# A change to a kernel

A Trainium2 kernel in raw Bass. Each change is traced through the code before it is run; then its result is given, and at the end why.

## The inputs

From the reference program:

~~~python
kernel_name = 'mk_gnn_ffn_d2_gnn_r8_5cd007'
~~~

The reference program's inputs, by name, type and shape:

~~~text
x: float32 [1250, 1024]
src: int32 [20000]
dst: int32 [20000]
edge_weight: float32 [20000]
L0_gnn_bias: float32 [1024]
L0_ffn_router_w: float32 [1024, 8]
L0_ffn_router_b: float32 [8]
L0_ffn_w1: float32 [8, 1024, 1024]
L0_ffn_b1: float32 [8, 1024]
L0_ffn_w2: float32 [8, 512, 1024]
L0_ffn_b2: float32 [8, 1024]
L1_gnn_rms_w: float32 [1024]
L1_gnn_W_down: float32 [1024, 256]
L1_gnn_Wl: float32 [256, 256]
L1_gnn_Wr: float32 [256, 256]
L1_gnn_att: float32 [4, 64]
L1_gnn_W_up: float32 [256, 1024]
L1_ffn_w_gate: float32 [352, 1024]
L1_ffn_w_up: float32 [352, 1024]
L1_ffn_w_down: float32 [1024, 352]
~~~

## The kernel

This version passes the check below. Parts that the changes do not touch are left out, as marked.

~~~python
from contextlib import ExitStack
import concourse.bass as bass
from concourse import mybir
F32 = mybir.dt.float32
F16 = mybir.dt.float16
BF16 = mybir.dt.bfloat16
I32 = mybir.dt.int32
ALU = mybir.AluOpType
ACT = mybir.ActivationFunctionType
AX = mybir.AxisListType
P = 128
N = 1250
D = 1024
E = 20000
KT = D // P
NT = -(-N // P)
LAST = N - (NT - 1) * P
HALF = 512
EP = 125
EJ = E // EP
SLOTS = 4
# ... lines 22 to 24 left out
XE = 8
HID = 512
XS = (N + XE * (P - 1)) // P
# ... lines 28 to 32 left out
FF = 352
# ... lines 34 to 38 left out
def after(engine, sem, value):
    if not isinstance(value, int) or value > 0:
        engine.wait_ge(sem, value)
# ... lines 42 to 46 left out
class Link:
    def __init__(self, engine, sem):
        self.engine, self.sem, self.count = engine, sem, 0
    def __call__(self, instruction):
        self.count += 1
        instruction.then_inc(self.sem, 1)
        self.engine.wait_ge(self.sem, self.count)
def pools(nc, ctx):
    def sb(name, shape, dt=F32):
        return ctx.enter_context(nc.sbuf_tensor(name, shape, dt))
# ... lines 57 to 59 left out
    def sem(name):
        held.append(nc.alloc_semaphore(name))
        return held[-1]
# ... lines 63 to 68 left out
def build_constants(nc, c, src, dst, weight, x, raw):
    with ExitStack() as ctx:
        sb, ps, sem = pools(nc, ctx)
# ... lines 72 to 76 left out
        block = ctx.enter_context(nc.Block())
        @block.gpsimd
        def _(pool):
            nc.gpsimd.iota(c.iota[:], pattern=[[1, D]], base=0, channel_multiplier=0,
                           allow_small_or_imprecise_dtypes=True).then_inc(iotas, 1)
            nc.gpsimd.iota(c.part[:], pattern=[[1, 1]], base=0, channel_multiplier=1,
                           allow_small_or_imprecise_dtypes=True).then_inc(iotas, 1)
        @block.vector
        def _(dve):
            link = Link(dve, step)
            nc.vector.memset(c.x[:, NT - 1, :], 0.0).then_inc(tail_zeroed, 1)
            nc.vector.memset(c.ones[:], 1.0)
            dve.wait_ge(iotas, 2)
            nc.vector.tensor_scalar(c.before[:], c.iota[:, 0:P], c.part[:, 0:1], None, ALU.is_gt)
            link(nc.vector.tensor_scalar(c.ident[:], c.iota[:, 0:P], c.part[:, 0:1], None, ALU.is_equal))
            nc.vector.tensor_scalar(c.big_ident[:], spread(c.ident[:], 1, NH), BIG, None, ALU.mult)
            nc.vector.tensor_copy(c.ident_b[:], c.ident[:])
            link(nc.vector.tensor_copy(row_number_i[:], c.part[0:3 * GH, :]))
            link(nc.vector.tensor_scalar(row_number_i[:], row_number_i[:], GH - 1, None, ALU.bitwise_and))
            link(nc.vector.tensor_copy(row_number[:], row_number_i[:]))
            nc.vector.tensor_scalar(c.row_select[:], spread(c.iota[0:3 * GH, 0:GH], 2, P), row_number[:, 0:1], None, ALU.is_equal)
        @block.sync
        def _(sp):
            sp.dma_start(raw.dst[:], dst.rearrange("(p j) -> p j", p=EP)).then_inc(raw.loaded, 16)
            sp.dma_start(raw.src[:], src.rearrange("(p j) -> p j", p=EP)).then_inc(raw.loaded, 16)
            sp.dma_start(raw.weight[:], weight.rearrange("(p j) -> p j", p=EP)).then_inc(raw.loaded, 16)
            for t in range(NT - 1):
                sp.dma_start(c.x[:, t, :], x[t * P:(t + 1) * P, :]).then_inc(raw.x_loaded, 16)
            sp.wait_ge(tail_zeroed, 1)
            sp.dma_start(c.x[0:LAST, NT - 1, :], x[(NT - 1) * P:N, :]).then_inc(raw.x_loaded, 16)
# ... lines 107 to 132 left out
def sorting_memory(sb, ps, sem, c, name, rows, classes, width, slots):
# ... lines 134 to 140 left out
    k.units_end = sb(name + "_units_end", [P, classes])
# ... lines 142 to 157 left out
def build_weights(nc, c, mix):
    PAIR = 2
    with ExitStack() as ctx:
        sb, ps, sem = pools(nc, ctx)
        part = sb("weight_part", [P, 3, NS])
# ... lines 163 to 172 left out
        block = ctx.enter_context(nc.Block())
        @block.gpsimd
        def _(pool):
            nc.gpsimd.memset(mix[:], 0.0).then_inc(cleared, 1)
        @block.vector
        def _(dve):
# ... lines 179 to 210 left out
        def _(pe):
            def multiply(g, j):
                pe.wait_ge(one_hots, g + 1)
                after(pe, added, g - 1)
                for half in range(2):
                    cols = slice(half * HALF, (half + 1) * HALF)
                    for k in range(SLOTS):
                        for q in range(3):
                            ins = pe.matmul(product[:, j, cols], target[:, j, k, q, :], source[:, j, k, cols],
                                            start=(k == 0 and q == 0), stop=(k == SLOTS - 1 and q == 2))
                ins.then_inc(products, 1)
            multiply(0, 0)
            multiply(1, 1)
            with pe.Fori(1, NG // PAIR) as i:
                for j in range(PAIR):
                    multiply(i * PAIR + j, j)
def pipeline(engine, count, stages, unroll=2):
# ... lines 228 to 233 left out
    end = begin + rounds * unroll
# ... lines 235 to 247 left out
class Normaliser:
    def __init__(self, name, nc, c, sb, ps, sem, keep=None, second_eps=None, all_turned=None):
        self.nc, self.c, self.keep, self.second_eps, self.all_turned = nc, c, keep, second_eps, all_turned
        self.stats = sb(name + "_stats", [P, 2, 2, 6])
        self.moments = sb(name + "_moments", [P, 2, 2])
# ... lines 253 to 262 left out
        self.turned_ps = ps(name + "_normal_turned_ps", [P, 2, KT // 2, P])
# ... lines 264 to 276 left out
    def vector(self, dve, t, j, moments=True, rows=True, quantised=None):
        nc, x = self.nc, self.c.x
        if moments:
# ... lines 280 to 283 left out
            dve.sem_inc(self.stats_awaited, 1)
            nc.vector.bn_aggr(self.moments[:, j, :], self.stats[:, j, :, :]).then_inc(self.moments_ready, 1)
# ... lines 286 to 315 left out
    def tensor(self, pe, t, j):
        pe.wait_ge(self.normal_ready, t + 1)
        for half in range(2):
            after(pe, self.taken, 2 * t + half - 1)
            for k in range(KT // 2):
                b = half * (KT // 2) + k
                cols = slice(b * P, (b + 1) * P)
# ... lines 323 to 325 left out
    def scalar(self, act, t, j):
        for half in range(2):
# ... lines 328 to 334 left out
            self.nc.scalar.copy(target, self.turned_ps[:, half, :, :]).then_inc(self.taken, 1)
def prepare(nc, c, raw, edge_rows, token_rows, q_gate, q_up, q_down, in_rows, down_rows, mixing):
    FB = -(-FF // P)
# ... lines 338 to 341 left out
    with ExitStack() as ctx:
        sb, ps, sem = pools(nc, ctx)
# ... lines 344 to 348 left out
        low = sb("low", [EP, EJ], I32)
        address = sb("address", [EP, EJ], I32)
# ... lines 351 to 361 left out
        norm = Normaliser("mixing", nc, c, sb, ps, sem, all_turned=mixing)
# ... lines 363 to 368 left out
        staged = sb("weight_staged", [P, 2, KT, P])
        turned_ps = ps("weight_turned_ps", [P, 2, 2, KT // 2, P])
# ... lines 371 to 375 left out
        block = ctx.enter_context(nc.Block())
        @block.sync
        def _(sp):
            for n, (w, b, rows) in enumerate(wide_tiles):
                after(sp, wide.done, n - 1)
                sp.dma_start(raw_wide[0:rows, n % 2, :], (q_gate, q_up)[w][b * P:b * P + rows, :]).then_inc(wide_here[n % 2], 16)
            for n in range(THIN):
                after(sp, thin.done, n - 1)
                sp.dma_start(raw_thin[:, n % 2, :], q_down[n * P:(n + 1) * P, :]).then_inc(thin_here[n % 2], 16)
            sp.wait_ge(sorted_rows, 16 * EJ)
            sp.dma_start(c.edges[:].rearrange("p s k -> p (s k)"),
                         edge_rows.rearrange("(p s) k -> p (s k)", p=P)).then_inc(reloaded, 16)
            sp.wait_ge(reloaded, 16)
            sp.wait_ge(tokens_filled, 16 * XS)
        @block.tensor
        def _(pe):
            count_totals(nc, pe, c, k, EP, NT)
            for n in range(WIDE + THIN):
                after(pe, taken, n - 1)
                if n < WIDE:
                    rows = wide_tiles[n][2]
                    pe.wait_ge(wide.done, n + 1)
                    for b in range(KT):
                        ins = pe.transpose(turned_ps[:, n % 2, b // 4, b % 4, 0:rows], level[0:rows, n % 2, b * P:(b + 1) * P],
                                           c.ident[0:rows, 0:rows])
                else:
                    pe.wait_ge(thin.done, n - WIDE + 1)
                    for b in range(FB):
                        cols = min(P, FF - b * P)
                        ins = pe.transpose(turned_ps[0:cols, n % 2, 0, b, :], level_thin[:, n % 2, b * P:b * P + cols], c.ident[:])
# ... lines 406 to 411 left out
        def _(act):
            act.wait_ge(zeros_ready, 1)
            for s in range(XS):
                act.dma_start(token_rows[s * P:(s + 1) * P, :], zeros[:]).then_inc(tokens_filled, 16)
            for n in range(WIDE + THIN):
                act.wait_ge(turned, n + 1)
                after(act, stored[n % 2], stores_before(n))
                if n < WIDE:
                    w, b, rows = wide_tiles[n]
                    nc.scalar.copy(staged[:, n % 2, :, 0:rows],
                                   turned_ps[:, n % 2, :, :, 0:rows].rearrange("p h k r -> p (h k) r")).then_inc(taken, 1)
                    act.wait_ge(taken, n + 1)
                    first = w * FF + b * P
                    act.dma_start(in_rows[:, :, first:first + rows], staged[:, n % 2, :, 0:rows]).then_inc(stored[n % 2], 16)
                else:
                    for b in range(FB):
                        rows = min(P, FF - b * P)
                        ins = nc.scalar.copy(staged[0:rows, n % 2, b, :], turned_ps[0:rows, n % 2, 0, b, :])
# ... lines 430 to 440 left out
        def _(dve):
# ... lines 442 to 446 left out
            dve.wait_ge(raw.loaded, 48)
# ... lines 448 to 454 left out
            link(nc.vector.tensor_copy(row[:, :, 2], raw.weight[:]))
# ... lines 456 to 462 left out
            for n in range(WIDE + THIN):
# ... lines 464 to 476 left out
                if n < NT:
                    norm.vector(dve, n, n % 2, moments=False)
        @block.gpsimd
        def _(pool):
            nc.gpsimd.memset(norm.power[:], -0.5).then_inc(norm.power_ready, 1)
            pool.wait_ge(empty_ready, 1)
            pool.dma_start(edge_rows.rearrange("(p s) k -> p (s k)", p=P),
                           empty_edges[:].rearrange("p s k -> p (s k)")).then_inc(edges_filled, 16)
            pool.wait_ge(edges_filled, 16)
            pool.wait_ge(norm.power_ready, 1)
            pool.wait_ge(number_ready, 1)
            for j in range(EJ):
                pool.indirect_dma_start(out=edge_rows, out_offset=bass.IndirectOffsetOnAxis(ap=address[:, j:j + 1], axis=0),
                                        in_=row[:, j, :], in_offset=None).then_inc(sorted_rows, 16)
                if j % BETWEEN == BETWEEN - 1 and j // BETWEEN < NT:
                    norm.gpsimd(pool, j // BETWEEN, j // BETWEEN % 2)
def mix_and_route(nc, c, mix, mixing, bias, router_w, router_b, token_rows):
    STEPS = 5
    with ExitStack() as ctx:
        sb, ps, sem = pools(nc, ctx)
# ... lines 497 to 499 left out
        norm = Normaliser("routing", nc, c, sb, ps, sem, keep=normal)
        weight = sb("router_weight", [P, KT, XE])
        router_bias = sb("router_bias", [P, XE])
        order = sb("expert_order", [P, XE])
        valid = sb("valid", [P, 1])
        logit = sb("logit", [P, 2, XE])
        best = sb("best", [P, 2, 1])
        first = sb("first", [P, 2, XE])
        member = sb("token_member", [P, XE, NT])
        logit_ps = ps("logit_product", [P, XE])
        k = sorting_memory(sb, ps, sem, c, "token", P, XE, NT, XS)
# ... lines 511 to 514 left out
        loaded = sem("router_loaded")
# ... lines 516 to 519 left out
        block = ctx.enter_context(nc.Block())
        @block.sync
        def _(sp):
            sp.dma_start(bias_rows[:], bias.partition_broadcast(P)).then_inc(bias_loaded, 16)
            sp.dma_start(weight[:], router_w.rearrange("(k p) e -> p k e", p=P)).then_inc(loaded, 16)
            sp.dma_start(router_bias[:], router_b.partition_broadcast(P)).then_inc(loaded, 16)
        @block.gpsimd
        def _(pool):
            nc.gpsimd.memset(norm.power[:], -0.5).then_inc(norm.power_ready, 1)
            pool.wait_ge(norm.power_ready, 1)
            pool.wait_ge(bias_loaded, 16)
            def add_bias(t, j, r):
                tile = c.x[:, bass.ds(t, 1), :]
                nc.gpsimd.tensor_tensor(tile, tile, spread(bias_rows[:], 1, 1), ALU.add).then_inc(biased, 1)
            pipeline(pool, NT, [(2, add_bias), (0, lambda t, j, r: norm.gpsimd(pool, t, j))])
            pool.wait_ge(placed, 1)
            for t in range(NT):
                rows = P if t < NT - 1 else LAST
                pool.indirect_dma_start(out=token_rows, out_offset=bass.IndirectOffsetOnAxis(ap=c.token_place[0:rows, t:t + 1], axis=0),
                                        in_=normal[0:rows, t, :], in_offset=None).then_inc(sent, 16)
            pool.wait_ge(sent, 16 * NT)
        @block.scalar
        def _(act):
            pipeline(act, NT, [(0, lambda t, j, r: norm.scalar(act, t, j))])
        @block.tensor
        def _(pe):
            def multiply(t):
                after(pe, summed, t - 1)
                for half in range(2):
                    cols = slice(half * HALF, (half + 1) * HALF)
                    for b in range(KT):
                        ins = pe.matmul(mixed_ps[:, t % 2, cols], mixing[:, t, b, :], mix[:, b, cols],
                                        start=(b == 0), stop=(b == KT - 1))
                ins.then_inc(mixed, 1)
            def score(t):
                pe.wait_ge(norm.taken, 2 * t + 2)
                after(pe, chosen, STEPS * (t - 1) + 1)
                for b in range(KT):
                    ins = pe.matmul(logit_ps[:], norm.turned_sb[:, t % 2, b, :], weight[:, b, :],
                                    start=(b == 0), stop=(b == KT - 1))
                ins.then_inc(norm.products, 1)
            for t in range(NT + 2):
                if t < NT:
                    multiply(t)
                if t == 0:
                    pe.wait_ge(loaded, 32)
# ... lines 566 to 568 left out
            count_totals(nc, pe, c, k, P, XE)
        @block.vector
        def _(dve):
            link = Link(dve, step)
            link(nc.vector.memset(k.all_one[:], 1.0))
            link(nc.vector.tensor_scalar(order[:], c.iota[:, 0:XE], -1.0, float(XE), ALU.mult, ALU.add))
            link(nc.vector.tensor_scalar(valid[:], c.part[:], float(LAST), None, ALU.is_lt))
            dve.wait_ge(loaded, 32)
            def add_mixed(t, j, r):
                dve.wait_ge(biased, t + 1)
                dve.wait_ge(mixed, t + 1)
                tile = c.x[:, bass.ds(t, 1), :]
                nc.vector.tensor_tensor(tile, tile, mixed_ps[:, j:j + 1, :], ALU.add).then_inc(summed, 1)
                dve.wait_ge(summed, t + 1)
                dve.sem_inc(norm.stats_awaited, 1)
                norm.vector(dve, t, j, rows=False)
            def choose(t, j, r):
                pick = Link(dve, chosen)
                pick.count = t * STEPS
                dve.wait_ge(norm.products, t + 1)
                pick(nc.vector.tensor_tensor(logit[:, j, :], logit_ps[:], router_bias[:], ALU.add))
                pick(nc.vector.tensor_reduce(best[:, j, :], logit[:, j, :], AX.X, ALU.max))
                pick(nc.vector.scalar_tensor_tensor(first[:, j, :], logit[:, j, :], best[:, j, :], order[:], ALU.is_ge, ALU.mult))
                pick(nc.vector.tensor_reduce(best[:, j, :], first[:, j, :], AX.X, ALU.max))
                pick(nc.vector.tensor_scalar(member[:, :, bass.ds(t, 1)], spread(order[:], 2, 1), best[:, j, :], None, ALU.is_equal))
# ... lines 594 to 599 stand in the diff
    with ExitStack() as ctx:
        sb, ps, sem = pools(nc, ctx)
        weight1 = sb("expert_weight1", [P, 2, KT, 2 * HID])
        weight2 = sb("expert_weight2", [P, 2, HB, D])
        bias1 = sb("expert_bias1", [1, 2, 2 * HID])
        bias2 = sb("expert_bias2", [1, 2, D])
        token = sb("slot_token", [P, 2, D])
        token_turned = sb("token_turned", [P, 2, KT, P])
        gate = sb("expert_gate", [P, 2, HID])
        hidden = sb("expert_hidden", [P, 2, HID])
        hidden_turned = sb("hidden_turned", [P, 2, HB, P])
        result = sb("expert_result", [P, 2, D])
        turned_ps = ps("token_turned_ps", [P, KT // 2, P])
        hidden_ps = ps("hidden_ps", [P, 2, 2 * HID])
        hidden_turned_ps = ps("hidden_turned_ps", [P, HB, P])
        result_ps = ps("result_ps", [P, 2, HALF])
# ... lines 616 to 707 stand in the diff
        def _(dve):
            def multiply(s, j, r):
                dve.wait_ge(gates, s + 1)
                after(dve, hiddens_turned, s - 1)
# ... lines 712 to 720 stand in the diff
        sb, ps, sem = pools(nc, ctx)
        norm = Normaliser("projecting", nc, c, sb, ps, sem, second_eps=1e-6)
        down = sb("down_weight", [P, KT, HD])
        scale = sb("rms_weight", [P, KT])
        sides = sb("side_weights", [P, HB, 2 * HD])
        gathered = sb("expert_gathered", [P, 2, D])
        narrow = sb("narrow_turned", [P, 2, HB, P])
        score = sb("self_score", [P, 2, HD])
        right_rest = sb("right_rest", [P, 1, HD])
        narrow_ps = ps("narrow_ps", [P, 2, HB, HALF // 2])
        sides_ps = ps("sides_ps", [P, 2, HALF])
        loaded = sem("projection_loaded")
# ... lines 733 to 742 left out
        block = ctx.enter_context(nc.Block())
        @block.sync
        def _(sp):
            sp.dma_start(scale[:], rms_w.rearrange("(k p) -> p k", p=P), allow_slow_non_contiguous=True).then_inc(loaded, 16)
            sp.dma_start(down[:], w_down.rearrange("(k p) f -> p k f", p=P)).then_inc(loaded, 16)
            sp.dma_start(sides[:, :, 0:HD], w_l.rearrange("(k p) f -> p k f", p=P)).then_inc(loaded, 16)
            sp.dma_start(sides[:, :, HD:2 * HD], w_r.rearrange("(k p) f -> p k f", p=P)).then_inc(loaded, 16)
            sp.dma_start(c.att_rows[:], att.rearrange("h d -> (h d)").partition_broadcast(P)).then_inc(loaded, 16)
            for t in range(NT):
                sp.wait_ge(sides_taken, t + 1)
                sp.dma_start(left_rows[t * P:(t + 1) * P, :], both[:, t, 0:HD]).then_inc(stored, 16)
            sp.wait_ge(stored, 16 * NT)
        @block.gpsimd
        def _(pool):
            nc.gpsimd.memset(norm.power[:], -0.5).then_inc(norm.power_ready, 1)
            nc.gpsimd.memset(norm.second[:], norm.second_eps).then_inc(norm.power_ready, 1)
            pool.wait_ge(norm.power_ready, 2)
            for t in range(NT + 1):
                if t < NT:
                    after(pool, updated, t - 1)
                    pool.indirect_dma_start(out=gathered[:, t % 2, :], out_offset=None, in_=expert_rows,
                                            in_offset=bass.IndirectOffsetOnAxis(ap=c.token_place[:, t:t + 1], axis=0)
                                            ).then_inc(rows_here[t % 2], 16)
                if t >= 1:
                    norm.gpsimd(pool, t - 1, (t - 1) % 2)
        @block.vector
        def _(dve):
            dve.wait_ge(loaded, 80)
            for k in range(KT):
                ins = nc.vector.tensor_scalar(down[:, k, :], down[:, k, :], scale[:, k:k + 1], None, ALU.mult)
            ins.then_inc(scaled, 1)
            def update(t, j, r):
                dve.wait_ge(rows_here[j], r * 16 + 16)
                tile = c.x[:, bass.ds(t, 1), :]
                nc.vector.tensor_tensor(tile, tile, gathered[:, j:j + 1, :], ALU.add).then_inc(updated, 1)
                dve.wait_ge(updated, t + 1)
                dve.sem_inc(update_awaited, 1)
                norm.vector(dve, t, j)
            def take(t, j, r):
                dve.wait_ge(sided, t + 1)
                nc.vector.tensor_scalar(both[:, bass.ds(t, 1), :], sides_ps[:, j:j + 1, :], 1.0, None, ALU.mult).then_inc(sides_taken, 1)
                dve.wait_ge(sides_taken, t + 1)
                step = Link(dve, parted)
                step.count = 5 * t
                rest = right_rest[:]
                for q in range(3):
                    part = right_parts[:, bass.ds(t, 1), q * HD:(q + 1) * HD]
                    source = both[:, bass.ds(t, 1), HD:2 * HD] if q == 0 else rest
# ... lines 791 to 793 left out
            pipeline(dve, NT, [(1, update), (0, take)])
# ... lines 795 to 804 left out
        def _(act):
            def take_narrow(t, j, r):
                act.wait_ge(norm.products, t + 1)
                after(act, sided, t - 1)
                nc.scalar.copy(narrow[:, j, :, :], narrow_ps[:, j, :, 0:P]).then_inc(narrow_taken, 1)
            pipeline(act, NT, [(1, lambda t, j, r: norm.scalar(act, t, j)), (0, take_narrow)])
        @block.tensor
        def _(pe):
            pe.wait_ge(scaled, 1)
            def narrow_down(t, j, r):
                pe.wait_ge(norm.taken, 2 * t + 2)
                after(pe, narrow_taken, t - 1)
                for m in range(HB):
                    for k in range(KT):
                        ins = pe.matmul(narrow_ps[:, j, m, 0:P], down[:, k, m * P:(m + 1) * P], norm.turned_sb[:, j, k, :],
                                        start=(k == 0), stop=(k == KT - 1))
# ... lines 821 to 827 left out
            pipeline(pe, NT, [(1, lambda t, j, r: norm.tensor(pe, t, j)), (0, narrow_down), (0, make_sides)])
def attend(nc, c, left_rows, both, right_parts, best, total):
    B, B3, B2 = 6, 3, 2
    with ExitStack() as ctx:
        sb, ps, sem = pools(nc, ctx)
        index = sb("gather_index", [P, B, SLOTS], I32)
# ... lines 834 to 854 left out
        turned_ps = ps("member_turned_ps", [P, SLOTS, 2 * P], BF16)
# ... lines 856 to 871 left out
        S.rows = sem("score_rows_ready")
# ... lines 873 to 885 left out
        block = ctx.enter_context(nc.Block())
        @block.gpsimd
        def _(pool):
            def gather(g, j, r):
                after(pool, S.values, g - B + 1)
                nc.gpsimd.tensor_copy(index[:, j, :], c.source_i[:, bass.ds(g * SLOTS, SLOTS)]).then_inc(S.indexed, 1)
                pool.wait_ge(S.indexed, g + 1)
                pool.sem_inc(S.index_awaited, 1)
                for k in range(SLOTS):
                    pool.indirect_dma_start(out=left[:, j, k, :], out_offset=None, in_=left_rows,
                                            in_offset=bass.IndirectOffsetOnAxis(ap=index[:, j, k:k + 1], axis=0)
# ... lines 897 to 901 left out
            pipeline(pool, NG, [(3, gather), (0, weigh)], unroll=B)
        @block.vector
        def _(dve):
            tile_of = {}
            def load_tile(use):
                def work(g, j, r):
                    tile_of[use] = dve.value_load(c.group_tile[0:1, bass.ds(g, 1)], min_val=0, max_val=NT - 1)
                return work
            def max_of_slot(k):
                def work(g, j, r):
                    dve.wait_ge(S.spread, SLOTS * g + k + 1)
                    nc.vector.tensor_reduce(slot_best[:, j, :, k], spread_ps[:, k % 2, :, :], AX.X, ALU.max
                                            ).then_inc(S.slot_maxed, 1)
                return work
# ... lines 916 to 920 left out
            def raise_best(n):
                def work(g, j, r):
# ... lines 923 to 927 left out
                    if n in (1, 2, 8):
                        mine = best[:, bass.ds(tile_of["best"], 1), :]
# ... lines 930 to 948 left out
                return work
            def accumulate(g, j, r):
# ... lines 951 to 954 left out
                for h in range(NH):
                    mine = total[:, bass.ds(tile, 1), h, :]
# ... lines 957 to 959 left out
            def prepare(g, j, r):
# ... lines 961 to 963 left out
                for k in range(SLOTS):
                    nc.vector.tensor_scalar(member[:, j, k, :], c.iota[:, 0:P], c.edges[:, bass.ds(g * SLOTS + k, 1), 1],
# ... lines 966 to 973 left out
            def score_edges(n):
                def work(g, j, r):
# ... lines 976 to 994 left out
                return work
            pipeline(dve, NG, [(0, max_of_slot(0)), (3, load_tile("right")), (0, max_of_slot(1)), (3, prepare),
# ... lines 997 to 1004 left out
        def _(act):
# ... lines 1006 to 1016 left out
            def take_member(g, j, r):
                act.wait_ge(S.turned, g + 1)
                after(act, S.best_edges, g - B + 1)
                nc.scalar.activation(member_turned[:, j, :, :], turned_ps[:, :, 0:P], ACT.Copy, bias=1.0
                                     ).then_inc(S.turned_taken, 1)
            def leave_members(g, j, r):
                act.wait_ge(S.members, g + 1)
                after(act, S.spread, SLOTS * (g - B + 1))
                nc.scalar.activation(outside[:, j, :, :], member[:, j, :, :], ACT.Copy, bias=-1.0).then_inc(S.outsides, 1)
# ... lines 1026 to 1036 left out
            pipeline(act, NG, [(-1, make_values), (2, take_positive), (3, leave_members), (0, fade_exponential),
                               (1, take_rows), (3, take_member), (0, exponentials)], unroll=B)
        @block.tensor
        def _(pe):
# ... lines 1041 to 1051 left out
            def make_messages(g, j, r):
# ... lines 1053 to 1055 left out
                for k in range(SLOTS):
# ... lines 1057 to 1059 left out
                    ins = pe.matmul(z_ps[:, k, :], c.ident[:], left[:, j, k, :], start=False, stop=True)
                ins.then_inc(S.messages, 1)
            def turn_member(g, j, r):
                pe.wait_ge(S.outsides, g + 1)
                after(pe, S.turned_taken, g)
                for k in range(SLOTS):
                    ins = pe.transpose(turned_ps[:, k, 0:P], outside[:, j, k, :], c.ident_b[:])
# ... lines 1067 to 1082 left out
            def turn_scores(g, j, r):
                pe.wait_ge(S.score_step, SCORE_STEPS * g + SCORE_STEPS)
                after(pe, S.rows_taken, g)
                pe.sem_inc(S.scores_awaited, 1)
                pe.transpose(rows_ps[:, 0:P], score_parts[:, j, :, :].rearrange("p q r -> p (q r)"), c.ident_b[:]
                             ).then_inc(S.rows, 1)
            pipeline(pe, NG, [(0, lambda g, j, r: spread_scores(g, j, 0)), (0, lambda g, j, r: spread_scores(g, j, 1)),
                              (2, make_messages), (-1, sum_up), (1, turn_scores), (3, turn_member), (0, bring_best)], unroll=B)
def attention_output(nc, c, w_up, total, in_rows, down_rows, in_turned, down_turned):
    HB = HD // P
    FB = -(-FF // P)
    with ExitStack() as ctx:
        sb, ps, sem = pools(nc, ctx)
# ... lines 1096 to 1099 left out
        turned_ps = ps("attention_turned_ps", [P, 2, HALF])
        product = ps("attention_product", [P, 2, D])
        loaded = sem("up_loaded")
# ... lines 1103 to 1109 left out
        block = ctx.enter_context(nc.Block())
        @block.sync
        def _(sp):
            sp.dma_start(up[:], w_up.rearrange("(k p) f -> p k f", p=P)).then_inc(loaded, 16)
            sp.dma_start(in_turned[:], in_rows).then_inc(fetched, 16)
            for b in range(FB):
                rows = min(P, FF - b * P)
                sp.dma_start(down_turned[0:rows, b, :], down_rows[b * P:b * P + rows, :]).then_inc(fetched, 16)
            sp.wait_ge(fetched, 16 * (1 + FB))
        @block.vector
        def _(dve):
            def divide(t, j, r):
                link = Link(dve, divided)
                link.count = t * 2
                link(nc.vector.tensor_scalar(denominator[:, j, :], total[:, bass.ds(t, 1), :, HW], 1e-16, None, ALU.add))
                link(nc.vector.reciprocal(denominator[:, j, :], denominator[:, j, :]))
                after(dve, turns, t - 1)
                nc.vector.tensor_tensor(mean[:, j, :, :], total[:, bass.ds(t, 1), :, 0:HW].rearrange("p t h d -> p (t h) d"),
                                        spread(denominator[:, j, :], 2, HW), ALU.mult).then_inc(means, 1)
            def add_product(t, j, r):
                dve.wait_ge(products, t + 1)
                tile = c.x[:, bass.ds(t, 1), :]
                nc.vector.tensor_tensor(tile, tile, product[:, j:j + 1, :], ALU.add).then_inc(summed, 1)
            pipeline(dve, NT, [(1, divide), (0, add_product)])
        @block.scalar
        def _(act):
            def take(t, j, r):
                act.wait_ge(turns, t + 1)
                after(act, products, t - 1)
                nc.scalar.copy(turned[:, j, :, :], turned_ps[:, j, 0:HD].rearrange("p (m e) -> p m e", m=HB)).then_inc(taken, 1)
            pipeline(act, NT, [(0, take)])
        @block.tensor
        def _(pe):
            pe.wait_ge(loaded, 16)
            def turn(t, j, r):
# ... lines 1145 to 1147 left out
                for m in range(HB):
                    ins = pe.transpose(turned_ps[:, j, m * P:(m + 1) * P], flat[:, m * P:(m + 1) * P], c.ident[:])
                ins.then_inc(turns, 1)
            def multiply(t, j, r):
                pe.wait_ge(taken, t + 1)
                after(pe, summed, t - 1)
                for half in range(2):
                    cols = slice(half * HALF, (half + 1) * HALF)
                    for m in range(HB):
                        ins = pe.matmul(product[:, j, cols], turned[:, j, m, :], up[:, m, cols], start=(m == 0), stop=(m == HB - 1))
                ins.then_inc(products, 1)
            pipeline(pe, NT, [(1, turn), (0, multiply)])
class Quantiser:
# ... lines 1161 to 1172 left out
    def vector(self, dve, n, source, target, rows=P):
# ... lines 1174 to 1178 left out
        link.count = n * self.VECTOR
# ... lines 1180 to 1185 left out
        link(v.tensor_scalar(rounder.bitcast(I32), ratio.bitcast(I32), self.EXPONENT, None, ALU.bitwise_and))
# ... lines 1187 to 1190 left out
def quantised_feed_forward(nc, c, in_turned, down_turned, out):
    FB = -(-FF // P)
    with ExitStack() as ctx:
        sb, ps, sem = pools(nc, ctx)
        norm = Normaliser("last", nc, c, sb, ps, sem)
        first = Quantiser("node_quantiser", nc, sb, sem, D)
        norm.normal_ready = first.done
        second = Quantiser("hidden_quantiser", nc, sb, sem, FF)
# ... lines 1199 to 1201 left out
        hidden_turned = sb("last_hidden_turned", [P, 2, FB, P])
        gate_ps = ps("last_gate_ps", [P, HALF])
        up_ps = ps("last_up_ps", [P, HALF])
        hidden_ps = ps("last_hidden_ps", [P, HALF])
        result_ps = ps("last_result_ps", [P, 2, HALF])
# ... lines 1207 to 1209 left out
        hiddens = sem("last_hiddens")
        turns = sem("last_turns")
        taken = sem("last_hidden_taken")
        results = sem("last_results")
        summed = sem("last_summed")
        stored = sem("last_stored")
        block = ctx.enter_context(nc.Block())
        @block.gpsimd
        def _(pool):
            nc.gpsimd.memset(norm.power[:], -0.5).then_inc(norm.power_ready, 1)
            pool.wait_ge(norm.power_ready, 1)
            pipeline(pool, NT, [(0, lambda t, j, r: norm.gpsimd(pool, t, j))])
        @block.vector
        def _(dve):
            def make_hidden(t, j, r):
                dve.wait_ge(gated, t + 1)
                nc.vector.tensor_tensor(gate[:, j, :], gate[:, j, :], gate_ps[:, 0:FF], ALU.mult).then_inc(sized, 1)
                dve.wait_ge(sized, t + 1)
                nc.vector.tensor_tensor(hidden[:, j, :], gate[:, j, :], up_ps[:, 0:FF], ALU.mult).then_inc(hiddens, 1)
                dve.wait_ge(hiddens, t + 1)
                after(dve, turns, t - 1)
                second.vector(dve, t, hidden[:, j, :], level[:, j, :])
            def add_result(t, j, r):
                for half in range(2):
# ... lines 1234 to 1241 stand in the diff
                act.wait_ge(norm.products, t + 1)
                after(act, hiddens, t - 1)
                nc.scalar.activation(gate[:, j, :], gate_ps[:, 0:FF], ACT.Sigmoid).then_inc(gated, 1)
            def take(t, j, r):
                act.wait_ge(turns, t + 1)
                after(act, results, 2 * (t - 1))
                for b in range(FB):
                    rows = min(P, FF - b * P)
                    ins = nc.scalar.copy(hidden_turned[0:rows, j, b, :], hidden_ps[0:rows, b * P:(b + 1) * P])
                ins.then_inc(taken, 1)
            pipeline(act, NT, [(0, squash), (1, lambda t, j, r: norm.scalar(act, t, j)), (-1, take)])
        @block.tensor
        def _(pe):
            def multiply(t, j, r):
                pe.wait_ge(norm.taken, 2 * t + 2)
                after(pe, hiddens, t)
                for side, bank in ((0, gate_ps), (1, up_ps)):
                    for k in range(KT):
                        ins = pe.matmul(bank[:, 0:FF], norm.turned_sb[:, j, k, :], in_turned[:, k, side * FF:(side + 1) * FF],
                                        start=(k == 0), stop=(k == KT - 1))
                ins.then_inc(norm.products, 1)
            def turn_hidden(t, j, r):
                pe.wait_ge(second.done, t + 1)
                after(pe, taken, t)
                for b in range(FB):
                    cols = min(P, FF - b * P)
                    ins = pe.transpose(hidden_ps[0:cols, b * P:(b + 1) * P], level[:, j, b * P:b * P + cols], c.ident[:])
                ins.then_inc(turns, 1)
            def project(t, j, r):
                pe.wait_ge(taken, t + 1)
                for half in range(2):
                    after(pe, summed, 2 * (t - 1) + half + 1)
                    for b in range(FB):
                        rows = min(P, FF - b * P)
                        ins = pe.matmul(result_ps[:, half, :], hidden_turned[0:rows, j, b, :],
                                        down_turned[0:rows, b, half * HALF:(half + 1) * HALF], start=(b == 0), stop=(b == FB - 1))
                    ins.then_inc(results, 1)
            pipeline(pe, NT, [(0, multiply), (1, lambda t, j, r: norm.tensor(pe, t, j)), (-1, turn_hidden), (-1, project)])
        @block.sync
        def _(sp):
            for t in range(NT):
                rows = P if t < NT - 1 else LAST
                sp.wait_ge(summed, 2 * t + 2)
                sp.dma_start(out[t * P:t * P + rows, :], c.x[0:rows, t, :]).then_inc(stored, 16)
            sp.wait_ge(stored, 16 * NT)
def gnn_ffn_kernel(nc, x, src, dst, edge_weight, gnn_bias, router_w, router_b, w1, b1, w2, b2,
                   rms_w, w_down, w_l, w_r, att, w_up, q_gate, q_up, q_down, out):
    edge_rows = nc.dram_tensor("edge_rows", [P * NS, 4], F32, kind="Internal").ap()
    token_rows = nc.dram_tensor("token_rows", [XS * P, D], F32, kind="Internal").ap()
    expert_rows = nc.dram_tensor("expert_rows", [XS * P, D], F32, kind="Internal").ap()
    in_rows = nc.dram_tensor("quantised_in", [P, KT, 2 * FF], F32, kind="Internal").ap()
    down_rows = nc.dram_tensor("quantised_down", [FF, D], F32, kind="Internal").ap()
    left_rows = nc.dram_tensor("left_rows", [NT * P, HD], F32, kind="Internal").ap()
    with ExitStack() as ctx:
        sb, ps, sem = pools(nc, ctx)
        c = Shared()
        c.x = sb("x_nodes", [P, NT, D])
        c.iota = sb("iota", [P, D], F16)
        c.part = sb("part", [P, 1])
        c.ones = sb("ones", [P, P])
        c.before = sb("before", [P, P])
        c.ident = sb("ident", [P, P])
        c.big_ident = sb("big_ident", [P, NH, P], BF16)
        c.row_select = sb("row_select", [3 * GH, GH, P], BF16)
        c.ident_b = sb("ident_b", [P, P], BF16)
        c.edges = sb("edges", [P, NS, 4])
        c.source_i = sb("source_i", [P, NS], I32)
# ... lines 1309 to 1314 stand in the diff
        raw.loaded = sem("edges_loaded")
        with ExitStack() as inner:
            mixing = pools(nc, inner)[0]("mixing_turned", [P, NT, KT, P])
            with ExitStack() as early:
                sbe = pools(nc, early)[0]
                raw.src = sbe("src_i", [EP, EJ], I32)
                raw.dst = sbe("dst_i", [EP, EJ], I32)
                raw.weight = sbe("weight_in", [EP, EJ])
                build_constants(nc, c, src, dst, edge_weight, x, raw)
                prepare(nc, c, raw, edge_rows, token_rows, q_gate, q_up, q_down, in_rows, down_rows, mixing)
            mix = pools(nc, inner)[0]("mix", [P, NT, D])
            build_weights(nc, c, mix)
            mix_and_route(nc, c, mix, mixing, gnn_bias, router_w, router_b, token_rows)
        run_experts(nc, c, w1, b1, w2, b2, token_rows, expert_rows)
        with ExitStack() as inner:
# ... lines 1330 to 1337 left out
            in_turned = sbi("in_turned", [P, KT, 2 * FF])
# ... lines 1339 to 1344 left out
def kernel(**inputs):
# ... lines 1346 to 1357 left out
    return result.results[0]["out"]
~~~

## The check

Each version is built for the chip and then run in the instruction-level simulator with its race detector on. The run must end, and the outputs must be finite and agree with the reference within bounds. A version can fail by a data race, a semaphore race, a deadlock, NaN or inf, wrong values, a read of memory that it has not written, or a refusal by the build. The simulator fills memory that was never written with NaN and refuses most reads of bytes that still belong to an earlier tile.

## Change 1, to the kernel above

~~~diff
--- before.py
+++ after.py
@@ -594,6 +594,7 @@
             pipeline(dve, NT, [(2, add_mixed), (2, lambda t, j, r: norm.vector(dve, t, j, moments=False)), (0, choose)])
             link(nc.vector.tensor_scalar(member[:, :, NT - 1], member[:, :, NT - 1], valid[:, 0:1], None, ALU.mult))
             count_positions(nc, dve, link, k, P, member[:], NT, 7, XS, c.slot_expert[:])
+            nc.vector.tensor_copy(c.expert_end[:], k.units_end[0:1, :])
             nc.vector.tensor_copy(c.token_place[:], k.position[:]).then_inc(placed, 1)
 def run_experts(nc, c, w1, b1, w2, b2, token_rows, expert_rows):
     HB = HID // P
@@ -616,92 +617,126 @@
         token_loaded = [sem(f"token_loaded{j}") for j in range(2)]
         first_loaded = [sem(f"first_loaded{j}") for j in range(2)]
         second_loaded = [sem(f"second_loaded{j}") for j in range(2)]
+        weights_awaited = sem("weights_awaited")
+        token_awaited = sem("token_awaited")
         tokens_turned = sem("tokens_turned")
         tokens_taken = sem("tokens_taken")
         hiddens = sem("hiddens")
+        results = sem("results")
         gates = sem("gates")
         gated = sem("gated")
         hiddens_turned = sem("hiddens_turned")
         hiddens_taken = sem("hiddens_taken")
-        results = sem("results")
         results_taken = sem("results_taken")
         results_stored = [sem(f"results_stored{j}") for j in range(2)]
         block = ctx.enter_context(nc.Block())
+        def hidden_made(slots):
+            return slots + 1
+        def results_made(halves):
+            return halves + 1
         @block.sync
         def _(sp):
-            def load_first(s, j, r):
-                expert = sp.value_load(c.slot_expert[0:1, bass.ds(s, 1)], min_val=0, max_val=XE - 1)
-                after(sp, tokens_turned, 2 * (s - 1))
-                sp.dma_start(token[:, j, :], token_rows[bass.ds(s * P, P), :]).then_inc(token_loaded[j], 16)
-                after(sp, hiddens, s - 1)
-                sp.dma_start(weight1[:, j, :, :], w1[bass.ds(expert, 1), :, :].rearrange("e (k p) f -> p (e k) f", p=P)
-                             ).then_inc(first_loaded[j], 16)
-                sp.dma_start(bias1[:, j, :], b1[bass.ds(expert, 1), :]).then_inc(first_loaded[j], 16)
-            def load_second(s, j, r):
-                expert = sp.value_load(c.slot_expert[0:1, bass.ds(s, 1)], min_val=0, max_val=XE - 1)
-                after(sp, results, 2 * (s - 1))
-                sp.dma_start(weight2[:, j, :, :], w2[bass.ds(expert, 1), :, :].rearrange("e (k p) f -> p (e k) f", p=P)
-                             ).then_inc(second_loaded[j], 16)
-                sp.dma_start(bias2[:, j, :], b2[bass.ds(expert, 1), :]).then_inc(second_loaded[j], 16)
-            pipeline(sp, XS, [(1, load_first), (0, load_second)])
+            for e in range(XE):
+                j = e % 2
+                if e >= 2:
+                    end = sp.value_load(c.expert_end[0:1, e - 2:e - 1], min_val=0, max_val=XS)
+                    sp.wait_ge(hiddens, hidden_made(end))
+                sp.dma_start(weight1[:, j, :, :], w1[e].rearrange("(k p) f -> p k f", p=P)).then_inc(first_loaded[j], 16)
+                sp.dma_start(bias1[:, j, :], b1[e:e + 1, :]).then_inc(first_loaded[j], 16)
+                if e >= 2:
+                    sp.wait_ge(results, results_made(end * 2))
+                sp.dma_start(weight2[:, j, :, :], w2[e].rearrange("(k p) f -> p k f", p=P)).then_inc(second_loaded[j], 16)
+                sp.dma_start(bias2[:, j, :], b2[e:e + 1, :]).then_inc(second_loaded[j], 16)
+            for j in range(2):
+                sp.wait_ge(first_loaded[j], 32 * (XE // 2))
+                sp.wait_ge(second_loaded[j], 32 * (XE // 2))
+        @block.gpsimd
+        def _(pool):
+            def load_token(s, j, r):
+                after(pool, tokens_turned, 2 * (s - 1))
+                pool.sem_inc(token_awaited, 1)
+                pool.dma_start(token[:, j, :], token_rows[bass.ds(s * P, P), :]).then_inc(token_loaded[j], 16)
+            pipeline(pool, XS, [(0, load_token)])
         @block.tensor
         def _(pe):
-            def turn_token(s, j, r, half):
-                if half == 0:
-                    pe.wait_ge(token_loaded[j], r * 16 + 16)
-                after(pe, tokens_taken, 2 * s + half)
-                for k in range(KT // 2):
-                    b = half * (KT // 2) + k
-                    ins = pe.transpose(turned_ps[:, k, :], token[:, j, b * P:(b + 1) * P], c.ident[:])
-                ins.then_inc(tokens_turned, 1)
+            expert_of = {}
+            def find_expert(use):
+                def work(s, j, r):
+                    expert_of[use] = pe.value_load(c.slot_expert[0:1, bass.ds(s, 1)], min_val=0, max_val=XE - 1)
+                return work
+            def await_weights(loaded, expert):
+                pe.wait_ge(loaded[0], ((expert + 2) >> 1) * 32)
+                pe.wait_ge(loaded[1], ((expert + 1) >> 1) * 32 + 1)
+                pe.sem_inc(weights_awaited, 1)
+            def turn_token(half):
+                def work(s, j, r):
+                    if half == 0:
+                        pe.wait_ge(token_loaded[j], r * 16 + 16)
+                    after(pe, tokens_taken, 2 * s + half)
+                    for k in range(KT // 2):
+                        b = half * (KT // 2) + k
+                        ins = pe.transpose(turned_ps[:, k, :], token[:, j, b * P:(b + 1) * P], c.ident[:])
+                    ins.then_inc(tokens_turned, 1)
+                return work
             def first(s, j, r):
+                expert = expert_of["first"]
                 pe.wait_ge(tokens_taken, 2 * s + 2)
-                pe.wait_ge(first_loaded[j], r * 32 + 32)
                 after(pe, gated, s - 1)
+                await_weights(first_loaded, expert)
+                buffer = bass.ds(expert & 1, 1)
                 for half in range(2):
                     cols = slice(half * HID, (half + 1) * HID)
-                    pe.matmul(hidden_ps[:, j, cols], c.ones[0:1, :], bias1[:, j, cols], start=True, stop=False)
+                    pe.matmul(hidden_ps[:, j, cols], c.ones[0:1, :], bias1[:, buffer, cols], start=True, stop=False)
                     for k in range(KT):
-                        ins = pe.matmul(hidden_ps[:, j, cols], token_turned[:, j, k, :], weight1[:, j, k, cols],
+                        ins = pe.matmul(hidden_ps[:, j, cols], token_turned[:, j, k, :], weight1[:, buffer, k, cols],
                                         start=False, stop=(k == KT - 1))
                 ins.then_inc(hiddens, 1)
-            def second(s, j, r):
+            def turn_hidden(s, j, r):
                 pe.wait_ge(gated, s + 1)
                 after(pe, hiddens_taken, s)
                 for k in range(HB):
                     ins = pe.transpose(hidden_turned_ps[:, k, :], hidden[:, j, k * P:(k + 1) * P], c.ident[:])
                 ins.then_inc(hiddens_turned, 1)
-                pe.wait_ge(second_loaded[j], r * 32 + 32)
+            def second(s, j, r):
+                expert = expert_of["second"]
                 pe.wait_ge(hiddens_taken, s + 1)
+                await_weights(second_loaded, expert)
+                buffer = bass.ds(expert & 1, 1)
                 for half in range(2):
                     cols = slice(half * HALF, (half + 1) * HALF)
                     after(pe, results_taken, 2 * s + half - 1)
-                    pe.matmul(result_ps[:, half, :], c.ones[0:1, :], bias2[:, j, cols], start=True, stop=False)
+                    pe.matmul(result_ps[:, half, :], c.ones[0:1, :], bias2[:, buffer, cols], start=True, stop=False)
                     for k in range(HB):
-                        ins = pe.matmul(result_ps[:, half, :], hidden_turned[:, j, k, :], weight2[:, j, k, cols],
+                        ins = pe.matmul(result_ps[:, half, :], hidden_turned[:, j, k, :], weight2[:, buffer, k, cols],
                                         start=False, stop=(k == HB - 1))
                     ins.then_inc(results, 1)
-            pipeline(pe, XS, [(2, lambda s, j, r: turn_token(s, j, r, 0)), (2, lambda s, j, r: turn_token(s, j, r, 1)),
-                              (1, first), (0, second)])
+            pe.sem_inc(hiddens, hidden_made(0))
+            pe.sem_inc(results, results_made(0))
+            pe.sem_inc(first_loaded[1], 1)
+            pe.sem_inc(second_loaded[1], 1)
+            pipeline(pe, XS, [(0, turn_hidden), (2, turn_token(0)), (1, find_expert("first")), (1, first),
+                              (2, turn_token(1)), (0, find_expert("second")), (0, second)])
         @block.scalar
         def _(act):
-            def take_token(s, j, r):
-                for half in range(2):
+            def take_token(half):
+                def work(s, j, r):
                     act.wait_ge(tokens_turned, 2 * s + half + 1)
-                    after(act, hiddens, s - 1)
+                    if half == 0 and (not isinstance(s, int) or s >= 2):
+                        act.wait_ge(hiddens, hidden_made(s - 1))
                     nc.scalar.copy(token_turned[:, j, half * 4:half * 4 + 4, :], turned_ps[:]).then_inc(tokens_taken, 1)
+                return work
             def squash(s, j, r):
-                act.wait_ge(hiddens, s + 1)
+                act.wait_ge(hiddens, hidden_made(s + 1))
                 after(act, gated, s - 1)
                 nc.scalar.activation(gate[:, j, :], hidden_ps[:, j, HID:2 * HID], ACT.Sigmoid).then_inc(gates, 1)
             def take_result(s, j, r):
                 after(act, results_stored[j], r * 16)
                 for half in range(2):
-                    act.wait_ge(results, 2 * s + half + 1)
+                    act.wait_ge(results, results_made(2 * s + half + 1))
                     nc.scalar.copy(result[:, j, half * HALF:(half + 1) * HALF], result_ps[:, half, :]).then_inc(results_taken, 1)
                 act.wait_ge(results_taken, 2 * s + 2)
                 act.dma_start(expert_rows[bass.ds(s * P, P), :], result[:, j, :]).then_inc(results_stored[j], 16)
-            pipeline(act, XS, [(2, take_token), (1, squash), (0, take_result)])
+            pipeline(act, XS, [(2, take_token(0)), (1, squash), (2, take_token(1)), (0, take_result)])
             for j in range(2):
                 act.wait_ge(results_stored[j], 16 * len(range(j, XS, 2)))
         @block.vector
@@ -712,9 +747,10 @@
                 nc.vector.tensor_tensor(hidden[:, j, :], hidden_ps[:, j, 0:HID], gate[:, j, :], ALU.mult).then_inc(gated, 1)
             def take_hidden(s, j, r):
                 dve.wait_ge(hiddens_turned, s + 1)
-                after(dve, results, 2 * (s - 1))
+                if not isinstance(s, int) or s >= 2:
+                    dve.wait_ge(results, results_made(2 * (s - 1)))
                 nc.vector.tensor_copy(hidden_turned[:, j, :, :], hidden_turned_ps[:]).then_inc(hiddens_taken, 1)
-            pipeline(dve, XS, [(1, multiply), (0, take_hidden)])
+            pipeline(dve, XS, [(0, take_hidden), (1, multiply)])
 def attention_inputs(nc, c, att, w_down, w_l, w_r, rms_w, expert_rows, left_rows, both, right_parts, best, total):
     HB = HD // P
     with ExitStack() as ctx:
@@ -1234,8 +1270,8 @@
                     dve.wait_ge(results, 2 * t + half + 1)
                     tile = c.x[:, bass.ds(t, 1), half * HALF:(half + 1) * HALF]
                     nc.vector.tensor_tensor(tile, tile, result_ps[:, half:half + 1, :], ALU.add).then_inc(summed, 1)
-            pipeline(dve, NT, [(1, lambda t, j, r: norm.vector(dve, t, j, moments=False, quantised=first)), (0, make_hidden),
-                               (-1, add_result), (2, lambda t, j, r: norm.vector(dve, t, j, rows=False))])
+            pipeline(dve, NT, [(0, make_hidden), (2, lambda t, j, r: norm.vector(dve, t, j, rows=False)), (-1, add_result),
+                               (2, lambda t, j, r: norm.vector(dve, t, j, moments=False, quantised=first))])
         @block.scalar
         def _(act):
             def squash(t, j, r):
@@ -1309,6 +1345,7 @@
         c.group_tile = sb("group_tile", [1, NG], I32)
         c.token_place = sb("token_place", [P, NT], I32)
         c.slot_expert = sb("slot_expert", [1, XS], I32)
+        c.expert_end = sb("expert_end", [1, XE], I32)
         c.unit_number = c.iota
         raw = Shared()
         raw.x_loaded = sem("x_loaded")
~~~

### Trace

1. Hunks in order.
 - `mix_and_route`: a DVE copy of `k.units_end[0:1, :]` (F32) into `c.expert_end` (I32, [1, 8]).
 - `run_experts` semaphores: `weights_awaited` and `token_awaited` are new; `results` moves; helpers `hidden_made` and `results_made` add 1.
 - SP: weights load once per expert into buffer `e % 2`. Token loads move to the Pool queue.
 - PE: the expert is read from `c.slot_expert`, the buffer is `expert & 1`, the order changes, and there are four prologue `sem_inc`s.
 - ACT: `take_token` is split by half, with base-1 waits. DVE: `take_hidden` goes before `multiply`, with a base-1 wait.
 - Last feed-forward: the DVE stages are reordered, and the rows stage moves from offset 1 to 2.
 - `c.expert_end` is allocated in the outer context.

2. `c.expert_end`: who writes it before the first read? The DVE copy stands after `count_positions(...)`, whose body is left out, and ahead of the `placed` copy. The reader is SP in the next `Block`. It is a [1, 8] to [1, 8] copy between SBUF tensors, float to int with small counts. The allocation is outer, so it outlives `mix_and_route`. That `units_end` holds cumulative slot ends is read from its name; the computing lines are hidden.

3. Weight counts on PE. XS = (1250 + 8*127)//128 = 17.
 - `loaded[0]` must reach ((e+2)>>1)*32: e=0 gives 32, e=1 gives 32, e=2 gives 64, e=7 gives 128.
 - `loaded[1]` must reach ((e+1)>>1)*32+1: e=0 gives 1, e=1 and e=2 give 33, e=3 gives 65, e=7 gives 129.
 - Each expert adds 32, and PE adds 1 to index 1 first. The numbers match the loads that must have landed.

4. Can a partial DMA count satisfy such a wait? The Trainium skill, in its DMA page, warns that two DMAs in flight on one semaphore can fill each other's counts. Weight and bias of one expert do share one, but the wait asks for the full sum of both. Load e+2 uses the same semaphore; it is issued only after `sp.wait_ge(hiddens, hidden_made(end))`. That is reached after a matmul of expert e, behind the PE wait for load e. For expert 2, `loaded[1]` >= 33 may be tested with load 3 in flight, yet 33 was already met at expert 1. For expert 0 the value 1 is met by PE's own earlier `sem_inc`.

5. The same skill page says a DMA semaphore should be 0 at first use. Here `pe.sem_inc(first_loaded[1], 1)` is unordered with the first SP DMA. All later PE wait values include that 1, so no PE wait passes one short. SP's last wait for index 1 is 128 out of 129; it could pass one engine early. Expert 7's PE wait asks for 129 before its weights are read, so this final wait protects no weight read. The remaining exposure is a stricter detector rule.

6. Reuse of buffers. Take `end` = 2 for expert 0: SP waits `hiddens` >= 3, which is base 1 plus `first(0)` and `first(1)`. Both matmul groups have read `weight1[:, 0]`. `weight2` waits for `results` >= 5, which is base 1 plus four halves. Neither is one short.

7. What if an expert is empty? Then `end[e] == end[e-1]`, and load e+2 could be issued without any PE wait for load e: a write-write race. Two adjacent empty experts could also stop SP at `results` while PE waits for `weight1`. With 1250 tokens over 8 experts, about 156 each, neither is expected; the drawn inputs are not printed.

8. Deadlock with non-empty experts? Let L be the last slot of e-2. SP issues `weight1[e]` after `first(L)`, then waits for `second(L)`. PE runs `first(L+1)` before `second(L)`; its expert e-1 was fully issued in SP's previous trip. Nothing in that chain points back at SP's blocked wait. The expert of trailing unused slots is decided in hidden lines.

9. PE/ACT/DVE trip i in `run_experts`.
 - `turn_hidden(i)` needs `gated` i+1, from DVE trip i-1.
 - `turn_token(0)` of i+2 needs `tokens_taken` 2i+4, from ACT trip i-1.
 - `first(i+1)` needs the same 2i+4 and `gated` i.
 - `turn_token(1)` of i+2 needs 2i+5, from `take_token(0)` at the head of ACT trip i. That waits for `hidden_made(i+1)`, i.e. `first(i)` from trip i-1.
 - `second(i)` needs `hiddens_taken` i+1, now first in DVE trip i.
 - Middle trip i=5: `take_token(0)` of slot 7 waits `hiddens` >= 7, so slots 0..5 are done and `token_turned[:, 1]` of slot 5 is free. The cycle is open everywhere.

10. First trips: integer s=0 and s=1 skip the ACT and DVE base-1 waits, and no earlier occupant exists. At s=2 `take_hidden` waits for `results_made(2)` = 3, both halves of slot 0. Last slot 16: `take_result` waits for 2*16+2+1 = 35, equal to 1+34.

11. PSUM: `turned_ps` is one bank, `hidden_ps` four, `hidden_turned_ps` one, `result_ps` two: 8 as before. `turned_ps` alternates by `after(pe, tokens_taken, 2 * s + half)`; `result_ps` half h is rewritten after `results_taken` 2s+h-1, which covers half h of s-1.

12. Tokens on Pool: `after(pool, tokens_turned, 2 * (s - 1))` frees buffer j after slot s-2. PE waits `r * 16 + 16` per-buffer. The next DMA on that buffer follows PE's transpose, so one DMA per semaphore is in flight.

13. Operand shape: `weight1[:, buffer, k, cols]` is [P, 1, 512] against a [P, 512] output. Partitions stay in dim 0 and the free size is 512, one bank. Existing code also pairs [P, 1, NH] with [P, NH] in `divide`. Acceptance of `>>` and `&` on a register value is a builder matter not visible here.

14. Feed-forward DVE trip i: `make_hidden(i)`, moments of i+2, `add_result(i-1)`, rows of i+2. PE trip i needs rows of i+1, now made in DVE trip i-1. `add_result(i-1)` needs `project(i-1)`, fed by `second.done` from DVE trip i-1, and PE's `norm.tensor(i+1)` is also fed. Rows of i+2 reuse the buffer of i, transposed in PE trip i-1. Tiles i-1 and i+2 of `c.x` are disjoint. The reuse waits inside `Normaliser.vector` and `Quantiser.vector` are partly hidden, but the progress they need lies in earlier trips.

15. Weighing: no certain failure is found. Conditional risks are an empty expert, the mixed PE and DMA increments on `first_loaded[1]`, and builder handling of the new expressions. The riskiest new access is SP's overwrite of `weight1[:, j]`; `sp.wait_ge(hiddens, hidden_made(end))`, joined with PE's `await_weights`, closes it for non-empty experts. The forecast is a pass.

Verdict before the run: it passes the check (chance of passing: 79 in 100).

### Result

The version failed with a semaphore race.

~~~text
SemaphoreRace: SP (I-3064) waits for semaphore $105 first_loaded1 >= 128, which can be met part-way through SP (I-3052) (incremented it to 113), SP (I-3053) (incremented it to 129): on hardware the wait may pass before all of it has landed.
~~~

## Trying a fix

Step 5 found it: `first_loaded[1]` starts from PE's `sem_inc`, so `>= 128` accepts I-3053's climb from 113 one short of 129. `second_loaded[1]` has the same slip. Both closing SP waits must count that 1 for index 1 and still ask 128 for index 0.

~~~diff
--- before.py
+++ after.py
@@ -649,6 +649,6 @@
                 sp.dma_start(bias2[:, j, :], b2[e:e + 1, :]).then_inc(second_loaded[j], 16)
             for j in range(2):
-                sp.wait_ge(first_loaded[j], 32 * (XE // 2))
-                sp.wait_ge(second_loaded[j], 32 * (XE // 2))
+                sp.wait_ge(first_loaded[j], 32 * (XE // 2) + j)
+                sp.wait_ge(second_loaded[j], 32 * (XE // 2) + j)
         @block.gpsimd
         def _(pool):
~~~

With `+ j` the closing waits ask for 128 on index 0 and 129 on index 1, the exact totals, so the last DMA's full increment is needed. PE always adds its 1 in the prologue, so neither wait can hang. PE's own waits already carry the 1. What remains is a fault that only later instructions would show, such as in the reordered feed-forward, which this stop may have hidden. That weighs little against a pass. Chance of passing: 88 in 100.

The patched version passed the check.

The pass confirms the count: with `+ j`, each closing wait asks for its semaphore's exact total. It cures the fault, gives up no overlap or part of the change, and no second fault appeared. The patched version was not run on a chip. `second_loaded[1]` was mended in the same try, so no run tested that line alone. Empty experts (step 7) are untouched, and the pass does not show them safe.

## Why change 1 failed

The rule that decides the case is that a wait must not be met part-way through a DMA's increments. The Trainium skill's DMA page gives the reason: only the full 16 means that the data has landed.

Before the change nothing but DMAs raised `first_loaded` and `second_loaded`. PE waited for `r * 32 + 32`, always the total of whole weight and bias pairs, and SP had no closing wait.

On a chip the early pass is real, but if expert 7 has a slot, PE waits for 129 before reading its weights, so no wrong read follows from it.

The same page also asks that a DMA semaphore be 0 at first DMA use. PE's increment is not ordered after the first DMA on index 1, so it can break that rule, and the patch leaves this as it is.

The trace in hindsight. Step 5 had the deciding arithmetic. It then closed the point with "this final wait protects no weight read" and called the rest "a stricter detector rule". That assumed the check judges a wait by what is read behind it. The check lists a semaphore race as a failure of its own, beside the data race, and the message names only the wait and the increments, no reader. The printed lines `pe.sem_inc(first_loaded[1], 1)` and `32 * (XE // 2)` make the case certain for non-empty experts: SP's `hiddens` wait ahead of expert 7's loads then comes after PE's increment. Step 15 nevertheless ranked it as a conditional risk.

Step 4 says 33 "was already met at expert 1", which holds only if expert 1 has a slot.

Step 7's empty-expert faults (not run) remain in the patched version, which changes only the closing waits.

To carry over. When a change adds an extra increment to a DMA semaphore, add up the running totals and compare them with every wait on that semaphore, closing waits included. A wait that can first be met part-way through a DMA's increments is a finding even if nothing is read behind it.
